# A change to a kernel

A Trainium2 kernel in raw Bass. Each change is traced through the code before it is run; then its result is given, and at the end why.

## The inputs

From the reference program:

~~~python
kernel_name = 'mk_gnn_preln_d2_gnn_r8_c069a6'
~~~

The reference program's inputs, by name, type and shape:

~~~text
x: float32 [6250, 256]
src: int32 [106250]
dst: int32 [106250]
edge_attr_4: float32 [106250, 4]
edge_attr_8: float32 [106250, 8]
edge_weight1: float32 [106250, 1]
node_vec1: float32 [6250, 1]
L0_gnn_Wq: float32 [256, 256]
L0_gnn_bq: float32 [256]
L0_gnn_Wk: float32 [256, 256]
L0_gnn_bk: float32 [256]
L0_gnn_Wv: float32 [256, 256]
L0_gnn_bv: float32 [256]
L0_gnn_Wo: float32 [256, 256]
L0_gnn_bo: float32 [256]
L1_gnn_sc_w0: float32 [64, 64]
L1_gnn_sc_w1: float32 [64, 64]
L1_gnn_lin1_w0: float32 [64, 64]
L1_gnn_lin1_w1: float32 [64, 64]
L1_gnn_fc_w1: float32 [8, 64]
L1_gnn_fc_w2: float32 [64, 256]
L1_gnn_lin2_w00: float32 [64, 64]
L1_gnn_lin2_w01: float32 [64, 64]
L1_gnn_lin2_w10: float32 [64, 64]
L1_gnn_lin2_w11: float32 [64, 64]
~~~

## The kernel

This version passes the check below. Parts that the changes do not touch are left out, as marked.

~~~python
import math
from contextlib import ExitStack
import concourse.bass as bass
from concourse import mybir
F32 = mybir.dt.float32
I32 = mybir.dt.int32
U32 = mybir.dt.uint32
ALU = mybir.AluOpType
ACT = mybir.ActivationFunctionType
AX_X = mybir.AxisListType.X
P = 128
N_NODES = 6250
N_EDGES = 106250
EMBED = 256
HEADS = 8
HDIM = EMBED // HEADS
MUL = 64
SCALARS = 8
EPS = 1e-5
TILES = 8
CHUNK = TILES * P
CHUNKS = -(-N_EDGES // CHUNK)
EDGE_TILES = CHUNKS * TILES
E_PAD = CHUNKS * CHUNK
NODE_TILES = 2 * (-(-(N_NODES + P) // (2 * P)))
N_PAD = NODE_TILES * P
HALF = TILES // 2
ROWS = 88
AGG0 = 3
MSG = HEADS + EMBED
AGG1 = 5
BLOCK_AT = (0, P, EMBED, EMBED + P, EMBED + P + MUL)
NEG = -1e30
UNROLL = 4
def build(nc, a):
    with ExitStack() as whole:
        s_turn = [whole.enter_context(nc.semaphore(f"s_turn_{e}")) for e in ("pool", "pe")]
        kv_table = nc.dram_tensor("kv_table", [N_PAD, 2 * EMBED], F32).ap()
        q_table = nc.dram_tensor("q_table", [N_PAD, EMBED], F32).ap()
        y_table = nc.dram_tensor("y_table", [N_PAD, EMBED], F32).ap()
        skip_table = nc.dram_tensor("skip_table", [N_PAD, EMBED], F32).ap()
        dst_rows = nc.dram_tensor("dst_rows", [P, EDGE_TILES], F32).ap()
        new_rows = nc.dram_tensor("new_rows", [P, EDGE_TILES], F32).ap()
        s_io = whole.enter_context(nc.semaphore("s_io"))
        K = Constants(nc, whole)
        K.turn_pe = s_turn[1]
        load_constants(nc, a, K, dst_rows, new_rows)
        nodes_before_attention(nc, a, K, kv_table, q_table)
        with ExitStack() as one:
            acc = one.enter_context(nc.sbuf_tensor("attn_sum", [ROWS, AGG0, N_PAD], F32))
            attention_edges(nc, a, K, acc, kv_table, q_table, dst_rows, new_rows, s_turn, 4, 64, 4)
            nodes_between(nc, a, K, acc, y_table, skip_table)
        with ExitStack() as two:
            acc = two.enter_context(nc.sbuf_tensor("conv_sum", [P, AGG1, N_PAD], F32))
            convolution_edges(nc, a, K, acc, y_table, s_turn, 4, 64)
            nodes_after(nc, a, K, acc, skip_table)
class Constants:
    def __init__(self, nc, ctx):
        def sb(name, shape, dt=F32):
            return ctx.enter_context(nc.sbuf_tensor(name, shape, dt))
        self.ident = sb("ident", [P, P])
        self.iota = sb("iota", [P, P])
        self.place = sb("place", [HEADS, AGG0, ROWS])
        self.dst_rel = sb("dst_rel", [P, EDGE_TILES])
        self.node_at = sb("node_at", [P, EDGE_TILES // 4])
        self.first = sb("first", [1, EDGE_TILES // 4], I32)
class Count:
    def __init__(self, eng, sem):
        self.eng, self.sem, self.n = eng, sem, 0
    def __call__(self, ins):
        self.n += 1
        ins.then_inc(self.sem, 1)
        self.eng.wait_ge(self.sem, self.n)
def wait_then(eng, sem, value, turn):
    eng.wait_ge(sem, value)
    eng.sem_inc(turn, 1)
def load_constants(nc, a, K, dst_rows, new_rows):
    GROUPS = EDGE_TILES // 4
    with ExitStack() as ctx:
        def sb(name, shape, dt=F32):
            return ctx.enter_context(nc.sbuf_tensor(name, shape, dt))
# ... lines 82 to 85 left out
        lin = sb("lin", [P, EDGE_TILES + 1])
        new = sb("new_line", [P, EDGE_TILES])
        part = sb("part", [P, 1])
        s_in = ctx.enter_context(nc.semaphore("s_in"))
        s_v = ctx.enter_context(nc.semaphore("s_prep"))
        s_out = ctx.enter_context(nc.semaphore("s_prep_out"))
        block = ctx.enter_context(nc.Block())
        @block.sync
        def _(sp):
            for dst, src in ((dst_t[:, :], a["dst_tile"]), (first_t[:, :], a["first"].to_broadcast([P, GROUPS])),
                             (lin_i[:, :], a["dst_line"]), (K.ident[:, :], a["ident"]),
                             (K.iota[:, :], a["iota"].to_broadcast([P, P])), (K.place[:, :, :], a["place"]),
                             (K.first[:, :], a["first"]), (part[:, :], a["part"])):
                sp.dma_start(dst, src).then_inc(s_in, 16)
            sp.wait_ge(s_v, 7)
            sp.dma_start(dst_rows, lin[:, 1:EDGE_TILES + 1]).then_inc(s_out, 16)
            sp.dma_start(new_rows, new[:, :]).then_inc(s_out, 16)
            sp.wait_ge(s_out, 32)
        @block.vector
        def _(v):
            step = Count(v, s_v)
            v.wait_ge(s_in, 16 * 8)
            step(v.tensor_copy(first_f[:, :], first_t[:, :]))
            step(v.tensor_copy(lin[:, :], lin_i[:, :]))
            step(v.tensor_tensor(K.dst_rel[:, :].rearrange("p (g t) -> p g t", t=4),
                                 dst_t[:, :].rearrange("p (g t) -> p g t", t=4),
                                 first_f[:, :].unsqueeze(2).to_broadcast([P, GROUPS, 4]), ALU.subtract))
            step(v.tensor_scalar(K.node_at[:, :], first_f[:, :], part[:, 0:1], None, ALU.add))
            step(v.tensor_tensor(new[:, :], lin[:, 1:EDGE_TILES + 1], lin[:, 0:EDGE_TILES], ALU.not_equal))
            step(v.tensor_scalar(new[:, :], new[:, :], NEG, None, ALU.mult))
            step(v.tensor_copy(part[:, :], part[:, :]))
def layer_stats(v, stats, mean, rstd, tmp, step):
    cnt = EMBED
    me, mo = stats[:, :, 1], stats[:, :, 4]
    step(v.tensor_tensor(mean[:, :], me, mo, ALU.add))
    step(v.tensor_scalar(mean[:, :], mean[:, :], 0.5, None, ALU.mult))
    step(v.tensor_tensor(tmp[:, :], me, mo, ALU.subtract))
    step(v.tensor_tensor(tmp[:, :], tmp[:, :], tmp[:, :], ALU.mult))
    step(v.tensor_tensor(rstd[:, :], stats[:, :, 2], stats[:, :, 5], ALU.add))
    step(v.tensor_scalar(rstd[:, :], rstd[:, :], 1.0 / cnt, EPS, ALU.mult, ALU.add))
    step(v.scalar_tensor_tensor(out=rstd[:, :], in0=tmp[:, :], scalar=0.25, in1=rstd[:, :],
                                op0=ALU.mult, op1=ALU.add))
class NodePass:
    def __init__(self, nc, ctx, name, K, x_sb, w_sb, width):
        def sb(n, shape):
            return ctx.enter_context(nc.sbuf_tensor(f"{name}_{n}", shape, F32))
        def sem(n):
            return ctx.enter_context(nc.semaphore(f"{name}_{n}"))
# ... lines 134 to 138 left out
        self.ps_t = [ctx.enter_context(nc.psum_tensor(f"{name}_turned{i}", [P, 2, P], F32)) for i in range(2)]
        self.ps_m = [ctx.enter_context(nc.psum_tensor(f"{name}_prod{i}", [P, 512 * -(-width // 512)], F32))
# ... lines 141 to 146 left out
    def statistics(self, v, step):
        with v.Fori(0, NODE_TILES) as i:
            v.bn_stats(self.stats[:, bass.ds(i, 1), :].rearrange("p a s -> p (a s)"),
                       self.x_sb[:, bass.ds(i, 1), :].rearrange("p a s -> p (a s)")).then_inc(self.s_stat, 1)
        v.wait_ge(self.s_stat, NODE_TILES)
        layer_stats(v, self.stats, self.shift, self.scale, self.tmp, step)
        v.sem_inc(self.s_var, 1)
        v.wait_ge(self.s_root, 1)
        step(v.reciprocal(self.scale[:, :], self.scale[:, :]))
        step(v.scalar_tensor_tensor(out=self.shift[:, :], in0=self.shift[:, :], scalar=-1.0,
                                    in1=self.scale[:, :], op0=ALU.mult, op1=ALU.mult))
        v.sem_inc(self.s_norm, 1)
    def scalar(self, act):
        act.wait_ge(self.s_var, 1)
        act.activation(self.scale[:, :], self.scale[:, :], ACT.Sqrt).then_inc(self.s_root, 1)
        act.wait_ge(self.s_norm, 1)
        def relu(j, s):
            act.activation(self.h[:, s, :], self.x_sb[:, bass.ds(j, 1), :].rearrange("p a f -> p (a f)"),
                           ACT.Relu, bias=self.shift[:, bass.ds(j, 1)],
                           scale=self.scale[:, bass.ds(j, 1)]).then_inc(self.s_h, 1)
        def copy(j, s, rounds):
            act.wait_ge(self.s_turned, j + 1)
            act.wait_ge(self.s_prod[s], rounds)
            act.activation(self.hT[:, s, :, :], self.ps_t[s][:, :, :], ACT.Copy).then_inc(self.s_copied, 1)
# ... lines 171 to 181 left out
    def tensor(self, pe):
        def turn(j, s):
            pe.wait_ge(self.s_h, j + 1)
            for c in range(2):
                mm = pe.transpose(self.ps_t[s][:, c, :], self.h[:, s, c * P:(c + 1) * P], self.K.ident[:, :])
            mm.then_inc(self.s_turned, 1)
        def project(j, s, rounds):
            pe.wait_ge(self.s_copied, j + 1)
            pe.wait_ge(self.s_taken[s], rounds)
            for n in range(0, self.width, 512):
                m = min(self.width, n + 512)
                for c in range(2):
                    mm = pe.matmul(self.ps_m[s][:, n:m], self.hT[:, s, c, :], self.w_sb[:, c, n:m],
                                   start=c == 0, stop=c == 1)
            mm.then_inc(self.s_prod[s], 1)
        turn(0, 0)
        with pe.Fori(0, NODE_TILES // 2 - 1) as i:
# ... lines 199 to 205 left out
def nodes_before_attention(nc, a, K, kv_table, q_table):
    WID = 3 * EMBED
    with ExitStack() as ctx:
        def sb(name, shape, dt=F32):
            return ctx.enter_context(nc.sbuf_tensor(name, shape, dt))
        def sem(name):
            return ctx.enter_context(nc.semaphore(name))
# ... lines 213 to 216 left out
        N = NodePass(nc, ctx, "pre", K, x_sb, w_sb, WID)
# ... lines 218 to 223 left out
        def _(sp):
            sp.dma_start(x_sb[:, 0:h, :], x_d[:, 0:h, :]).then_inc(s_x, 16)
            sp.dma_start(x_sb[:, h:NODE_TILES, :], x_d[:, h:NODE_TILES, :]).then_inc(s_x, 16)
            sp.dma_start(w_sb[:, :, :], a["wqkv"]).then_inc(s_w, 16)
            sp.dma_start(b_sb[:, :], a["bqkv"].to_broadcast([P, WID])).then_inc(s_w, 16)
            with sp.Fori(0, h) as i:
                for s in range(2):
                    sp.wait_ge(N.s_taken[s], i + 1)
                    row = bass.ds((2 * i + s) * P, P)
                    sp.dma_start(kv_table[row, :], o_sb[:, s, 0:2 * EMBED]).then_inc(s_stored[s], 16)
                    sp.dma_start(q_table[row, :], o_sb[:, s, 2 * EMBED:WID]).then_inc(s_stored[s], 16)
            for s in range(2):
                sp.wait_ge(s_stored[s], 32 * h)
        @block.vector
        def _(v):
            step = Count(v, N.s_step)
            v.wait_ge(s_w, 32)
            step(v.tensor_scalar(w_sb[:, :, 2 * EMBED:WID], w_sb[:, :, 2 * EMBED:WID], HDIM ** -0.5, None, ALU.mult))
            step(v.tensor_scalar(b_sb[:, 2 * EMBED:WID], b_sb[:, 2 * EMBED:WID], HDIM ** -0.5, None, ALU.mult))
            v.sem_inc(s_scaled, 1)
            v.wait_ge(s_x, 32)
            N.statistics(v, step)
            with v.Fori(0, h) as i:
                for s in range(2):
                    v.wait_ge(N.s_prod[s], i + 1)
                    v.wait_ge(s_stored[s], 32 * i)
                    v.tensor_tensor(o_sb[:, s, :], N.ps_m[s][:, 0:WID], b_sb[:, :],
                                    ALU.add).then_inc(N.s_taken[s], 1)
        @block.scalar
        def _(act):
            N.scalar(act)
        @block.tensor
        def _(pe):
            pe.wait_ge(s_scaled, 1)
            N.tensor(pe)
def attention_edges(nc, a, K, acc, kv_table, q_table, dst_rows, new_rows, s_turn, per, W, R):
    GR = TILES // per
    turn_pool, turn_pe = s_turn
    with ExitStack() as ctx:
        def sb(name, shape, dt=F32):
            return ctx.enter_context(nc.sbuf_tensor(name, shape, dt))
        def sem(name):
            return ctx.enter_context(nc.semaphore(name))
        def psum(name, shape):
            return ctx.enter_context(nc.psum_tensor(name, shape, F32))
        kv = sb("kv", [P, R, TILES, 2 * EMBED])
        idx = sb("idx", [P, R, TILES], I32)
        rows = sb("rows", [W, 2, CHUNK])
        new = sb("new", [HEADS, 2, CHUNK])
        qw = sb("qw", [W, 2, GR, EMBED])
        sel = sb("sel", [P, 2, TILES, W])
        selT = sb("selT", [W, CHUNK])
        prod = sb("prod", [P, 2, HALF, EMBED])
        score = sb("score", [P, 2, TILES * HEADS])
        top = sb("top", [HEADS, 2, CHUNK])
        diff = sb("diff", [P, TILES * HEADS])
        msg = sb("msg", [P, TILES, MSG])
        fall = sb("fall", [HEADS, 1])
        fade = sb("fade", [HEADS, 1])
        ps_q = [psum(f"ps_q{h}", [P, HALF, EMBED]) for h in range(2)]
        ps_s = psum("ps_s", [P, CHUNK])
        ps_a = [psum(f"ps_a{g}", [P, 512]) for g in range(2)]
        ps_top = ps_a[1][:, 448:512]
        ps_fade = ps_a[1][0:ROWS, 400:400 + AGG0]
        s_idx = [sem(f"s_idx{r}") for r in range(R)]
        s_kv = [sem(f"s_kv{r}") for r in range(R)]
        s_kv_used = [sem(f"s_kv_used{r}") for r in range(R)]
        s_rows = [sem(f"s_rows{u}") for u in range(2)]
        s_rows_used = [sem(f"s_rows_used{u}") for u in range(2)]
        (s_zero, s_selT, s_sel, s_q, s_mul, s_score, s_scoreT, s_run, s_top, s_diff, s_fall, s_fade,
         s_fadeR, s_exp, s_faded, s_msg, s_agg, s_sum) = (sem("s_" + n) for n in (
             "zero", "selT", "sel", "q", "mul", "score", "scoreT", "run", "top", "diff", "fall", "fade",
             "fadeR", "exp", "faded", "msg", "agg", "sum"))
        block = ctx.enter_context(nc.Block())
        U = UNROLL
        src_d = a["src_line"]
        dst_d = dst_rows.rearrange("p t -> (p t)").rearrange("(a n) -> a n", a=1)
        new_d = new_rows.rearrange("p t -> (p t)").rearrange("(a n) -> a n", a=1)
        NG4 = EDGE_TILES // 4
        @block.sync
        def _(sp):
            with sp.Fori(0, CHUNKS // U) as i:
                for m in range(U):
                    c, r, u, k = U * i + m, m % R, m % 2, i * (U // 2) + m // 2
                    sp.wait_ge(s_kv[r], (i * (U // R) + m // R) * 16 * TILES)
                    sp.dma_start(idx[:, r, :], src_d[bass.ds(c, 1), :, :].rearrange("a p t -> p (a t)")
                                 ).then_inc(s_idx[r], 16)
                    sp.wait_ge(s_rows_used[u], k)
                    col = bass.ds(c * CHUNK, CHUNK)
                    sp.dma_start(rows[:, u, :], dst_d[:, col].to_broadcast([W, CHUNK])).then_inc(s_rows[u], 16)
                    sp.dma_start(new[:, u, :], new_d[:, col].to_broadcast([HEADS, CHUNK])).then_inc(s_rows[u], 16)
                    for g in range(GR):
                        n0 = sp.value_load(K.first[0:1, bass.ds(c * GR + g, 1)], min_val=0, max_val=N_NODES)
                        sp.dma_start(qw[:, u, g, :], q_table[bass.ds(n0, W), :]).then_inc(s_rows[u], 16)
        @block.gpsimd
        def _(gp):
            with gp.Fori(0, CHUNKS // U) as i:
                for m in range(U):
                    r, k = m % R, i * (U // R) + m // R
                    wait_then(gp, s_idx[r], 16 * (k + 1), turn_pool)
                    wait_then(gp, s_kv_used[r], k, turn_pool)
                    for t in range(TILES):
                        gp.indirect_dma_start(kv[:, r, t, :], None, kv_table,
                                              bass.IndirectOffsetOnAxis(ap=idx[:, r, t:t + 1].bitcast(U32), axis=0)
                                              ).then_inc(s_kv[r], 16)
        @block.vector
        def _(v):
            v.memset(acc[:, :, :], 0.0).then_inc(s_zero, 1)
            v.memset(top[:, 1, CHUNK - 1:CHUNK], NEG).then_inc(s_zero, 1)
            v.wait_ge(s_zero, 2)
            def select(c, u, k):
                v.wait_ge(s_rows[u], 16 * (2 + GR) * (k + 1))
                for g in range(GR):
                    e = per * P
                    v.tensor_scalar(selT[:, g * e:(g + 1) * e], rows[:, u, g * e:(g + 1) * e],
                                    K.node_at[0:W, bass.ds(c * GR + g, 1)], None, ALU.is_equal).then_inc(s_selT, 1)
                v.tensor_tensor(sel[:, u, :, :], K.iota[:, 0:W].unsqueeze(1).to_broadcast([P, TILES, W]),
                                K.dst_rel[:, bass.ds(c * TILES, TILES)].unsqueeze(2).to_broadcast([P, TILES, W]),
                                ALU.is_equal).then_inc(s_sel, 1)
            def scores(c, r, u, k):
                v.wait_ge(s_kv[r], 16 * TILES * (k + 1))
                for h in range(2):
                    v.wait_ge(s_q, 2 * c + h + 1)
                    v.tensor_tensor(prod[:, h, :, :], kv[:, r, h * HALF:(h + 1) * HALF, 0:EMBED],
                                    ps_q[h][:, :, :], ALU.mult).then_inc(s_mul, 1)
                for h in range(2):
                    v.wait_ge(s_mul, 2 * c + h + 1)
                    v.tensor_reduce(score[:, u, h * HALF * HEADS:(h + 1) * HALF * HEADS],
                                    prod[:, h, :, :].rearrange("p t (h d) -> p (t h) d", d=HDIM),
                                    AX_X, ALU.add).then_inc(s_score, 1)
            def weigh(c, u):
                v.wait_ge(s_fadeR, c + 1)
                v.wait_ge(s_exp, c)
                v.tensor_tensor(diff[:, :], score[:, u, :], ps_top, ALU.subtract).then_inc(s_diff, 1)
            def run(c, u):
                v.wait_ge(s_scoreT, c + 1)
                v.wait_ge(s_top, c)
                v.tensor_tensor_scan(top[:, u, :], new[:, u, :], ps_s[0:HEADS, :], top[:, 1 - u, CHUNK - 1:CHUNK],
                                     ALU.add, ALU.max).then_inc(s_run, 1)
            def spread(c, u):
                v.wait_ge(s_run, c + 1)
                v.tensor_tensor_scan(top[:, u, CHUNK - 2::-1], new[:, u, CHUNK - 1:0:-1], top[:, u, CHUNK - 2::-1],
                                     top[:, u, CHUNK - 1:CHUNK], ALU.add, ALU.max).then_inc(s_top, 1)
                v.wait_ge(s_top, c + 1)
                v.wait_ge(s_fade, c)
                v.tensor_scalar(fall[:, :], top[:, 1 - u, CHUNK - 1:CHUNK], top[:, u, 0:1], 0.0,
                                ALU.subtract, ALU.min).then_inc(s_fall, 1)
                v.sem_inc(s_rows_used[u], 1)
            def messages(c, r):
                v.wait_ge(s_exp, c + 1)
                for h in range(2):
                    t = slice(h * HALF, (h + 1) * HALF)
                    ins = v.tensor_tensor(msg[:, t, HEADS:MSG].rearrange("p t (h d) -> p t h d", d=HDIM),
                                          kv[:, r, t, EMBED:2 * EMBED].rearrange("p t (h d) -> p t h d", d=HDIM),
                                          msg[:, t, 0:HEADS].unsqueeze(3).to_broadcast([P, HALF, HEADS, HDIM]),
                                          ALU.mult)
                    ins.then_inc(s_msg, 1)
                v.wait_ge(s_msg, 2 * c + 2)
                v.sem_inc(s_kv_used[r], 1)
            def first(c, g):
                return v.value_load(K.first[0:1, bass.ds(c * GR + g, 1)], min_val=0, max_val=N_NODES)
            def fade_sums(c):
                n0 = first(c, 0)
                v.wait_ge(s_sum, GR * c)
                v.tensor_tensor(acc[:, :, bass.ds(n0, 1)], acc[:, :, bass.ds(n0, 1)], ps_fade.unsqueeze(2),
                                ALU.mult).then_inc(s_faded, 1)
                v.wait_ge(s_faded, c + 1)
            def sums(c):
                for g in range(GR):
                    n0 = first(c, g)
                    v.wait_ge(s_agg, GR * c + g + 1)
                    v.wait_ge(s_sum, GR * c + g)
                    v.tensor_tensor(acc[:, :, bass.ds(n0, W)], acc[:, :, bass.ds(n0, W)],
                                    ps_a[g % 2][0:ROWS, 0:AGG0 * W].rearrange("p (k w) -> p k w", w=W),
                                    ALU.add).then_inc(s_sum, 1)
            def chunk(c, j, i):
                r, u, k = j % R, j % 2, i * (U // 2) + (j // 2)
                rk = i * (U // R) + j // R
                if c is not None:
                    select(c, u, k)
                b, br, bu = (c - 1) if c is not None else CHUNKS - 1, (j - 1) % R, (j - 1) % 2
                late = not isinstance(c, int) or c > 0
                if late:
                    weigh(b, bu)
                    fade_sums(b)
                if c is not None:
                    scores(c, r, u, rk)
                if late:
                    messages(b, br)
                if c is not None:
                    run(c, u)
                if late:
                    sums(b)
                if c is not None:
                    spread(c, u)
            walk(v, chunk)
        @block.scalar
        def _(act):
            def chunk(c, j, i):
                b = (c - 1) if c is not None else CHUNKS - 1
                if not isinstance(c, int) or c > 0:
                    act.wait_ge(s_diff, b + 1)
                    act.wait_ge(s_agg, GR * b)
                    act.activation(msg[:, :, 0:HEADS], diff[:, :].rearrange("p (t h) -> p t h", h=HEADS),
                                   ACT.Exp).then_inc(s_exp, 1)
                if c is not None:
                    act.wait_ge(s_fall, c + 1)
                    act.wait_ge(s_fadeR, c)
                    act.activation(fade[:, :], fall[:, :], ACT.Exp).then_inc(s_fade, 1)
            walk(act, chunk)
        @block.tensor
        def _(pe):
            def chunk(c, j, i):
                u, k = j % 2, i * (U // 2) + (j // 2)
                if c is not None:
                    pe.wait_ge(s_rows[u], 16 * (2 + GR) * (k + 1))
                    for h in range(2):
                        pe.wait_ge(s_selT, GR * c + (h + 1) * GR // 2)
                        if not isinstance(c, int) or c > 0:
                            pe.wait_ge(s_mul, 2 * c - 1 + h)
                        for t in range(h * HALF, (h + 1) * HALF):
                            mm = pe.matmul(ps_q[h][:, t - h * HALF, :], selT[:, t * P:(t + 1) * P],
                                           qw[:, u, t // per, :], start=True, stop=True)
                        mm.then_inc(s_q, 1)
                    pe.wait_ge(s_score, 2 * c + 2)
                    pe.wait_ge(s_run, c)
                    for t in range(TILES):
                        mm = pe.transpose(ps_s[0:HEADS, t * P:(t + 1) * P],
                                          score[:, u, t * HEADS:(t + 1) * HEADS], K.ident[:, :])
                    mm.then_inc(s_scoreT, 1)
                b, bu = (c - 1) if c is not None else CHUNKS - 1, (j - 1) % 2
                if not isinstance(c, int) or c > 0:
                    for g in range(GR):
                        pe.wait_ge(s_msg, 2 * b + (1 if (g + 1) * per <= HALF else 2))
                        pe.wait_ge(s_sum, GR * b + max(g - 1, 0))
                        if g == 1:
                            pe.wait_ge(s_faded, b + 1)
                        out = ps_a[g % 2][0:ROWS, 0:AGG0 * W].rearrange("p (k w) -> p k w", w=W)
                        for t in range(g * per, (g + 1) * per):
                            for m in range(AGG0):
                                mm = pe.matmul(out[:, m, :], msg[:, t, m * ROWS:(m + 1) * ROWS], sel[:, bu, t, :],
                                               start=t == g * per and m == 0, stop=t == (g + 1) * per - 1,
                                               skip_group_check=True)
                        mm.then_inc(s_agg, 1)
                if c is not None:
                    wait_then(pe, s_top, c + 1, turn_pe)
                    if not isinstance(c, int) or c > 0:
                        wait_then(pe, s_sum, GR * c, turn_pe)
                        wait_then(pe, s_diff, c, turn_pe)
                    for t in range(TILES):
                        mm = pe.transpose(ps_top[:, t * HEADS:(t + 1) * HEADS], top[:, u, t * P:(t + 1) * P],
                                          K.ident[0:HEADS, 0:HEADS])
                    wait_then(pe, s_fade, c + 1, turn_pe)
                    for m in range(AGG0):
                        mm = pe.matmul(ps_fade[:, m:m + 1], K.place[:, m, :], fade[:, :], start=True, stop=True)
                    mm.then_inc(s_fadeR, 1)
            walk(pe, chunk)
def walk(eng, chunk):
    chunk(0, 0, 0)
    with eng.Fori(0, CHUNKS // UNROLL - 1) as i:
        for j in range(1, UNROLL + 1):
            chunk(UNROLL * i + j, j, i)
    last = CHUNKS // UNROLL - 1
    for j in range(1, UNROLL):
        chunk(UNROLL * last + j, j, last)
    chunk(None, UNROLL, last)
def nodes_between(nc, a, K, acc, y_table, skip_table):
    WID = 2 * EMBED
    with ExitStack() as ctx:
        def sb(name, shape, dt=F32):
            return ctx.enter_context(nc.sbuf_tensor(name, shape, dt))
        def sem(name):
            return ctx.enter_context(nc.semaphore(name))
# ... lines 497 to 503 left out
        N = NodePass(nc, ctx, "mid", K, x_sb, w_sb, WID)
# ... lines 505 to 514 left out
        def _(sp):
            sp.dma_start(x_sb[:, :, :], a["x"].rearrange("(i p) f -> p i f", p=P)).then_inc(s_x, 16)
            for dst, src in ((w_sb[:, :, :], a["wys"]), (wo[:, :, :], a["wo"]), (nv[:, :], a["nv"]),
                             (bo[:, :], a["bo"].to_broadcast([P, EMBED]))):
                sp.dma_start(dst, src).then_inc(s_w, 16)
            with sp.Fori(0, h) as i:
                for s in range(2):
                    sp.wait_ge(N.s_taken[s], i + 1)
                    sp.dma_start(y_table[bass.ds((2 * i + s) * P, P), :], y_sb[:, s, :]).then_inc(s_stored[s], 16)
                    sp.dma_start(skip_table[bass.ds((2 * i + s) * P, P), :],
                                 x_sb[:, bass.ds(2 * i + s, 1), :].rearrange("p a f -> p (a f)")
                                 ).then_inc(s_stored[s], 16)
            for s in range(2):
                sp.wait_ge(s_stored[s], 32 * h)
        @block.vector
        def _(v):
            step = Count(v, N.s_step)
            step(v.tensor_scalar(acc[0:HEADS, 0, :], acc[0:HEADS, 0, :], 1e-15, None, ALU.max))
            v.reciprocal(acc[0:HEADS, 0, :], acc[0:HEADS, 0, :]).then_inc(s_recip, 1)
            v.wait_ge(s_recip, 1)
            v.wait_ge(s_w, 64)
            step(v.tensor_scalar(w_sb[:, :, 0:EMBED], w_sb[:, :, 0:EMBED], MUL ** -0.5, None, ALU.mult))
            step(v.tensor_scalar(w_sb[:, :, EMBED:WID], w_sb[:, :, EMBED:WID],
                                 math.sin(math.pi / 8.0) * MUL ** -0.5, None, ALU.mult))
            v.sem_inc(s_scaled, 1)
            v.wait_ge(s_x, 16)
            def normalise(j, s):
                v.wait_ge(s_spread, j + 1)
                v.tensor_tensor(mean_v[:, s, :, :], acc[:, :, bass.ds(j * P, P)],
                                ps_r[s][0:ROWS, 0:AGG0 * P].rearrange("p (k n) -> p k n", n=P),
                                ALU.mult).then_inc(s_mean, 1)
            def add(j, s):
                row = x_sb[:, bass.ds(j, 1), :].rearrange("p a f -> p (a f)")
                v.wait_ge(s_out, j + 1)
                v.tensor_tensor(row, row, ps_o[s][:, :, :].rearrange("p a b -> p (a b)"), ALU.add).then_inc(s_added, 1)
            normalise(0, 0)
            with v.Fori(0, h - 1) as i:
                for s in range(2):
                    normalise(2 * i + s + 1, 1 - s)
                    add(2 * i + s, s)
            normalise(NODE_TILES - 1, 1)
            add(NODE_TILES - 2, 0)
            add(NODE_TILES - 1, 1)
            v.wait_ge(s_added, NODE_TILES)
            step(v.tensor_tensor(x_sb[:, :, :], x_sb[:, :, :],
                                 bo[:, :].unsqueeze(1).to_broadcast([P, NODE_TILES, EMBED]), ALU.add))
            N.statistics(v, step)
            with v.Fori(0, h) as i:
                for s in range(2):
                    j = 2 * i + s
                    row = x_sb[:, bass.ds(j, 1), :].rearrange("p a f -> p (a f)")
                    v.wait_ge(N.s_prod[s], i + 1)
                    v.wait_ge(s_stored[s], 32 * i)
                    v.tensor_scalar(y_sb[:, s, :], N.ps_m[s][:, 0:EMBED], nv[:, bass.ds(j, 1)], None,
                                    ALU.mult).then_inc(s_y, 1)
                    v.wait_ge(s_y, j + 1)
                    v.scalar_tensor_tensor(out=row, in0=N.ps_m[s][:, EMBED:WID], scalar=nv[:, bass.ds(j, 1)],
                                           in1=row, op0=ALU.mult, op1=ALU.add).then_inc(N.s_taken[s], 1)
        @block.scalar
        def _(act):
            N.scalar(act)
        @block.tensor
        def _(pe):
            pe.wait_ge(s_w, 64)
            pe.wait_ge(s_recip, 1)
            pe.wait_ge(s_scaled, 1)
            def spread(j, s):
                pe.sem_inc(K.turn_pe, 1)
                for k in range(AGG0):
                    mm = pe.matmul(ps_r[s][0:ROWS, k * P:(k + 1) * P], K.place[:, k, :],
                                   acc[0:HEADS, 0, bass.ds(j * P, P)], start=True, stop=True)
                mm.then_inc(s_spread, 1)
            def out(j, s):
                pe.wait_ge(s_mean, j + 1)
                for k in range(AGG0):
                    mm = pe.matmul(ps_o[s][:, :, :].rearrange("p a b -> p (a b)"), mean_v[:, s, k, :], wo[:, k, :],
                                   start=k == 0, stop=k == AGG0 - 1)
                mm.then_inc(s_out, 1)
            spread(0, 0)
            with pe.Fori(0, h - 1) as i:
                for s in range(2):
                    pe.wait_ge(s_added, 2 * i)
                    spread(2 * i + s + 1, 1 - s)
                    out(2 * i + s, s)
            pe.wait_ge(s_added, NODE_TILES - 2)
            spread(NODE_TILES - 1, 1)
            out(NODE_TILES - 2, 0)
            out(NODE_TILES - 1, 1)
            N.tensor(pe)
def convolution_edges(nc, a, K, acc, y_table, s_turn, per, W):
    GR = EDGE_TILES // per
    U = 4
    with ExitStack() as ctx:
        def sb(name, shape, dt=F32):
            return ctx.enter_context(nc.sbuf_tensor(name, shape, dt))
        def sem(name):
            return ctx.enter_context(nc.semaphore(name))
        def psum(name, shape):
            return ctx.enter_context(nc.psum_tensor(name, shape, F32))
# ... lines 614 to 634 left out
        block = ctx.enter_context(nc.Block())
        turn_pool, turn_pe = s_turn
        @block.sync
        def _(sp):
            for dst, src in ((ea[:, :, :], a["ea"]), (fc1[:, :], a["fc1"]), (fc2[:, :, :], a["fc2"])):
                sp.dma_start(dst, src).then_inc(s_in, 16)
            def load(i):
                for m in range(U):
                    r = m // 2
                    if m % 2 == 0:
                        for k in range(2):
                            sp.wait_ge(s_y[m + k], i * 16 * per)
                        sp.dma_start(idx[:, r, :],
                                     a["src_line"][bass.ds(2 * i + r, 1), :, :].rearrange("a p t -> p (a t)")
                                     ).then_inc(s_idx[r], 16)
                    if not isinstance(i, int):
                        sp.wait_ge(s_hid, U * i + m - U + 1)
                    sp.dma_start(es[:, m, :], a["es"][bass.ds(U * i + m, 1), :, :].rearrange("a k n -> k (a n)")
                                 ).then_inc(s_es[m], 16)
            load(0)
            with sp.Fori(1, GR // U) as i:
                load(i)
        @block.gpsimd
        def _(gp):
            def gather(i):
                for m in range(U):
                    if m % 2 == 0:
                        wait_then(gp, s_idx[m // 2], 16 * (i + 1), turn_pool)
                    if not isinstance(i, int):
                        wait_then(gp, s_msg, U * i + m - U + 1, turn_pool)
                    for t in range(per):
                        q = (m % 2) * per + t
                        gp.indirect_dma_start(y[:, m, t, :], None, y_table,
                                              bass.IndirectOffsetOnAxis(ap=idx[:, m // 2, q:q + 1].bitcast(U32), axis=0)
                                              ).then_inc(s_y[m], 16)
            gather(0)
            with gp.Fori(1, GR // U) as i:
                gather(i)
        @block.vector
        def _(v):
            step = Count(v, s_prep)
            v.memset(acc[:, :, :], 0.0).then_inc(s_zero, 1)
            v.wait_ge(s_in, 48)
            step(v.tensor_scalar(fc2[:, :, :], fc2[:, :, :], 1.679 * MUL ** -0.5, None, ALU.mult))
            v.wait_ge(s_zero, 1)
            def messages(g, r, i):
                u = r % 2
                v.tensor_tensor(sel[:, u, :, :], K.iota[:, 0:W].unsqueeze(1).to_broadcast([P, per, W]),
                                K.dst_rel[:, bass.ds(g * per, per)].unsqueeze(2).to_broadcast([P, per, W]),
                                ALU.is_equal).then_inc(s_sel, 1)
                v.wait_ge(s_sel, g + 1)
                v.tensor_tensor(sel_ax[:, u, :, :, :],
                                sel[:, u, :, :].unsqueeze(2).to_broadcast([P, per, 3, W]),
                                ea[:, bass.ds(g * per, per), 1:4].unsqueeze(3).to_broadcast([P, per, 3, W]),
                                ALU.mult).then_inc(s_ax, 1)
                v.wait_ge(s_y[r], 16 * per * (i + 1))
                v.wait_ge(s_w, g + 1)
                y0 = y[:, r, :, 0:MUL]
                y1 = y[:, r, :, MUL:EMBED].rearrange("p t (c f) -> p t c f", c=3)
                v.tensor_tensor(msg[:, u, :, EMBED + MUL:].rearrange("p t (c f) -> p t c f", f=MUL)[:, :, 0:3:2, :],
                                ps_cb[u][:, :, 0:MUL].unsqueeze(2).to_broadcast([P, per, 2, MUL]),
                                y0.unsqueeze(2).to_broadcast([P, per, 2, MUL]), ALU.mult)
                v.tensor_tensor(msg[:, u, :, EMBED:].rearrange("p t (c f) -> p t c f", f=MUL)[:, :, 0:5:2, :],
                                ps_cb[u][:, :, MUL:P].unsqueeze(2).to_broadcast([P, per, 3, MUL]), y1, ALU.mult)
                v.wait_ge(s_ad, g + 1)
                v.tensor_tensor(msg[:, u, :, 0:MUL], w_ad[:, u, :, 0:MUL], y0, ALU.mult)
                v.tensor_tensor(msg[:, u, :, MUL:EMBED].rearrange("p t (c f) -> p t c f", c=3),
                                w_ad[:, u, :, MUL:P].unsqueeze(2).to_broadcast([P, per, 3, MUL]), y1,
                                ALU.mult).then_inc(s_msg, 1)
            def sums(g, j, i):
                u = j % 2
                n0 = v.value_load(K.first[0:1, bass.ds(g, 1)], min_val=0, max_val=N_NODES)
                v.wait_ge(s_agg, g + 1)
                v.wait_ge(s_sum[1 - u], 2 * i + (j + 1) // 2)
                v.tensor_tensor(acc[:, :, bass.ds(n0, W)], acc[:, :, bass.ds(n0, W)],
                                ps_a[u][:, 0:AGG1 * W].rearrange("p (k w) -> p k w", w=W),
                                ALU.add).then_inc(s_sum[u], 1)
            def group(g, j, i):
                if g is not None:
                    messages(g, j % U, i + j // U)
                if not isinstance(g, int) or g > 0:
                    sums(g - 1 if g is not None else GR - 1, j - 1, i)
            walk_groups(v, group, GR)
        @block.scalar
        def _(act):
            def silu(g, u):
                act.wait_ge(s_hid, g + 1)
                act.activation(hid[:, u, :], ps_h[u][:, 0:2 * P], ACT.Silu, scale=SCALARS ** -0.5).then_inc(s_silu, 1)
            def group(g, j, i):
                if g is None:
                    return
                if not isinstance(g, int) or g < GR - 1:
                    silu(g + 1, (j + 1) % 2)
                act.wait_ge(s_w, g + 1)
                u = j % 2
                for t in range(per):
                    ins = act.activation(w_ad[:, u, t, :], ps_ad[u][:, t, :], ACT.Copy,
                                         scale=ea[:, bass.ds(g * per + t, 1), 0:1].rearrange("p a b -> p (a b)"))
                ins.then_inc(s_ad, 1)
            act.wait_ge(s_in, 48)
            silu(0, 0)
            walk_groups(act, group, GR)
        @block.tensor
        def _(pe):
            def hidden(g, r, i):
                wait_then(pe, s_es[r], 16 * (i + 1), turn_pe)
                pe.matmul(ps_h[r % 2][:, 0:2 * P], fc1[:, :], es[:, r, :], start=True, stop=True).then_inc(s_hid, 1)
            def group(g, j, i):
                u = j % 2
                if g is not None:
                    if not isinstance(g, int) or g < GR - 1:
                        hidden(g + 1, (j + 1) % U, i + (j + 1) // U)
                    pe.wait_ge(s_silu, g + 1)
                    if not isinstance(g, int) or g > 1:
                        pe.wait_ge(s_msg, g - 1)
                    for t in range(per):
                        for q, out in enumerate((ps_ad[u], ps_cb[u])):
                            mm = pe.matmul(out[:, t, :], hid[:, u, (t % 2) * P:(t % 2 + 1) * P],
                                           fc2[:, t // 2, q * P:(q + 1) * P], start=True, stop=True)
                    mm.then_inc(s_w, 1)
                if not isinstance(g, int) or g > 0:
                    b, bu = (g - 1) if g is not None else GR - 1, (j - 1) % 2
                    pe.wait_ge(s_msg, b + 1)
                    pe.wait_ge(s_sum[bu], 2 * i + (j - 1) // 2)
                    out = ps_a[bu][:, 0:AGG1 * W].rearrange("p (k w) -> p k w", w=W)
                    for t in range(per):
                        for m in range(AGG1):
                            at = BLOCK_AT[m]
                            mm = pe.matmul(out[:, m, :], msg[:, bu, t, at:at + P],
                                           sel[:, bu, t, :] if m < 2 else sel_ax[:, bu, t, m - 2, :], start=t == 0 and m == 0, stop=t == per - 1,
                                           skip_group_check=True)
                    mm.then_inc(s_agg, 1)
            pe.wait_ge(s_in, 48)
            pe.wait_ge(s_prep, 1)
            hidden(0, 0, 0)
            walk_groups(pe, group, GR)
def walk_groups(eng, group, n):
    group(0, 0, 0)
    with eng.Fori(0, n // 4 - 1) as i:
        for j in range(1, 5):
            group(4 * i + j, j, i)
    last = n // 4 - 1
    for j in range(1, 4):
        group(4 * last + j, j, last)
    group(None, 4, last)
def nodes_after(nc, a, K, acc, skip_table):
    with ExitStack() as ctx:
        def sb(name, shape, dt=F32):
            return ctx.enter_context(nc.sbuf_tensor(name, shape, dt))
        def sem(name):
            return ctx.enter_context(nc.semaphore(name))
# ... lines 786 to 789 left out
        ps = [ctx.enter_context(nc.psum_tensor(f"ps_f{s}", [P, 512], F32)) for s in range(2)]
# ... lines 791 to 795 left out
        def _(sp):
            sp.dma_start(w_sb[:, :, :], a["wfin"].rearrange("k p f -> p k f")).then_inc(s_w, 16)
            sp.dma_start(nv[:, :], a["nv"]).then_inc(s_w, 16)
            sp.dma_start(x_sb[:, :, :], skip_table.rearrange("(i p) f -> p i f", p=P)).then_inc(s_x, 16)
            with sp.Fori(0, h) as i:
                for s in range(2):
                    j = 2 * i + s
                    sp.wait_ge(s_fin, j + 1)
                    sp.dma_start(a["out"][bass.ds(j * P, P), :],
                                 x_sb[:, bass.ds(j, 1), :].rearrange("p a f -> p (a f)")).then_inc(s_out, 16)
            sp.wait_ge(s_out, 16 * NODE_TILES)
        @block.vector
        def _(v):
            scale = math.cos(math.pi / 8.0) / math.sqrt(2 * MUL) / math.sqrt(20.0)
            v.wait_ge(s_w, 32)
            v.tensor_scalar(w_sb[:, 0:2, :], w_sb[:, 0:2, :], scale, None, ALU.mult).then_inc(s_scaled, 1)
            for low, m, f in ((True, slice(2, 4), scale / math.sqrt(3.0)), (False, slice(2, 4), scale),
                              (True, slice(4, 5), scale), (False, slice(4, 5), scale / math.sqrt(3.0))):
                q = slice(0, MUL) if low else slice(MUL, P)
                v.tensor_scalar(w_sb[q, m, :], w_sb[q, m, :], f, None, ALU.mult).then_inc(s_scaled, 1)
            v.wait_ge(s_x, 16)
            with v.Fori(0, h) as i:
                for s in range(2):
                    j = 2 * i + s
                    row = x_sb[:, bass.ds(j, 1), :].rearrange("p a f -> p (a f)")
                    v.wait_ge(s_prod[s], i + 1)
                    v.scalar_tensor_tensor(out=row, in0=ps[s][:, 0:EMBED], scalar=nv[:, bass.ds(j, 1)], in1=row,
                                           op0=ALU.mult, op1=ALU.add).then_inc(s_fin, 1)
        @block.scalar
        def _(act):
            with act.Fori(0, h) as i:
                for s in range(2):
                    act.wait_ge(s_prod[s], i)
                    act.activation(own[:, s, :, :], acc[:, :, bass.ds((2 * i + s) * P, P)], ACT.Copy).then_inc(s_own, 1)
        @block.tensor
        def _(pe):
            pe.wait_ge(s_scaled, 5)
            with pe.Fori(0, h) as i:
                for s in range(2):
                    pe.wait_ge(s_own, 2 * i + s + 1)
                    pe.wait_ge(s_fin, 2 * i)
                    for k in range(AGG1):
                        mm = pe.matmul(ps[s][:, 0:EMBED], own[:, s, k, :], w_sb[:, k, :], start=k == 0, stop=k == AGG1 - 1)
                    mm.then_inc(s_prod[s], 1)
def kernel(**inputs):
    import numpy as np
# ... lines 842 to 845 left out
    def rows(x, n, value=0):
        return np.concatenate([x, np.full((n - x.shape[0],) + x.shape[1:], value, x.dtype)])
    def by_tile(x):
        return np.ascontiguousarray(np.swapaxes(x.reshape(EDGE_TILES, P, *x.shape[1:]), 0, 1))
# ... lines 850 to 857 left out
    wqkv = np.concatenate([L0["Wk"].T, L0["Wv"].T, L0["Wq"].T], 1).reshape(2, P, 3 * EMBED).transpose(1, 0, 2)
    wo = np.concatenate([np.zeros((HEADS, EMBED), f), L0["Wo"].T]).reshape(AGG0, ROWS, EMBED).transpose(1, 0, 2)
    wys = np.zeros((EMBED, 2 * EMBED), f)
    wfin = np.zeros((AGG1, P, EMBED), f)
# ... lines 862 to 864 left out
    for c in range(3):
# ... lines 866 to 868 left out
        low, high = slice(0, MUL), slice(MUL, P)
        wfin[2 + c, low if c == 2 else high, MUL + c::3] = L1["lin2_w10"]
        wfin[2 + c, high if c == 2 else low, :MUL] = L1["lin2_w01"]
    wys = wys.reshape(2, P, 2 * EMBED).transpose(1, 0, 2)
    fc1 = np.zeros((2 * SCALARS, P), f)
# ... lines 874 to 876 left out
    fc2[:MUL, 0] = fc2[MUL:, 1] = np.concatenate(part, 1)
    place = np.zeros((HEADS, AGG0 * ROWS), f)
    for h in range(HEADS):
        place[h, h] = 1.0
        place[h, HEADS + h * HDIM:HEADS + (h + 1) * HDIM] = 1.0
    arrays = {
        "x": rows(d["x"], N_PAD),
        "src_line": src.reshape(CHUNKS, TILES, P).transpose(0, 2, 1),
        "dst_tile": by_tile(dst),
        "dst_line": np.lib.stride_tricks.sliding_window_view(ext, EDGE_TILES + 1)[::EDGE_TILES],
# ... lines 887 to 889 left out
        "part": np.arange(P, dtype=f)[:, None],
        "place": place.reshape(HEADS, AGG0, ROWS),
        "wqkv": wqkv, "bqkv": np.concatenate([L0["bk"], L0["bv"], L0["bq"]])[None],
        "wo": wo, "bo": L0["bo"][None], "wys": wys, "wfin": wfin, "fc1": fc1, "fc2": fc2,
# ... lines 894 to 899 left out
    for n, x in arrays.items():
        x = np.ascontiguousarray(x)
        feed["in_" + n] = x
        aps[n] = nc.dram_tensor("in_" + n, x.shape, mybir.dt.from_np(x.dtype), kind="ExternalInput").ap()
    aps["out"] = nc.dram_tensor("out", (N_PAD, EMBED), F32, kind="ExternalOutput").ap()
# ... lines 905 to 908 left out
~~~

## The check

Each version is built for the chip and then run in the instruction-level simulator with its race detector on. The run must end, and the outputs must be finite and agree with the reference within bounds. A version can fail by a data race, a semaphore race, a deadlock, NaN or inf, wrong values, a read of memory that it has not written, or a refusal by the build. The simulator fills memory that was never written with NaN and refuses most reads of bytes that still belong to an earlier tile. The race detector takes semaphore waits and drains, with what follows from them, as order. Queue order serves between TensorE's matmuls and transposes, except in the row-tile case below; on another engine it does not order a compute instruction's write after an earlier compute instruction's read, whatever the distance. It also counts as data races, when nothing orders them, two engines on one PSUM bank and 32-partition quadrant, reads included; two matmuls from different row tiles of one tiling mode into one bank and quadrant; and two Pool instructions in which different Q7 cores both read or both write the same 16 partitions, the cores being counted from each operand's start partition. A wait on an engine's compute instruction covers its earlier compute instructions. Most reads of SBUF or PSUM bytes last written under another tensor's name are refused, padding included.

## Change 1, to the kernel above

~~~diff
--- before.py
+++ after.py
@@ -290,6 +290,8 @@
         s_kv_used = [sem(f"s_kv_used{r}") for r in range(R)]
         s_rows = [sem(f"s_rows{u}") for u in range(2)]
         s_rows_used = [sem(f"s_rows_used{u}") for u in range(2)]
+        s_new = [sem(f"s_new{u}") for u in range(2)]
+        s_new_used = [sem(f"s_new_used{u}") for u in range(2)]
         (s_zero, s_selT, s_sel, s_q, s_mul, s_score, s_scoreT, s_run, s_top, s_diff, s_fall, s_fade,
          s_fadeR, s_exp, s_faded, s_msg, s_agg, s_sum) = (sem("s_" + n) for n in (
              "zero", "selT", "sel", "q", "mul", "score", "scoreT", "run", "top", "diff", "fall", "fade",
@@ -311,7 +313,8 @@
                     sp.wait_ge(s_rows_used[u], k)
                     col = bass.ds(c * CHUNK, CHUNK)
                     sp.dma_start(rows[:, u, :], dst_d[:, col].to_broadcast([W, CHUNK])).then_inc(s_rows[u], 16)
-                    sp.dma_start(new[:, u, :], new_d[:, col].to_broadcast([HEADS, CHUNK])).then_inc(s_rows[u], 16)
+                    sp.wait_ge(s_new_used[u], k)
+                    sp.dma_start(new[:, u, :], new_d[:, col].to_broadcast([HEADS, CHUNK])).then_inc(s_new[u], 16)
                     for g in range(GR):
                         n0 = sp.value_load(K.first[0:1, bass.ds(c * GR + g, 1)], min_val=0, max_val=N_NODES)
                         sp.dma_start(qw[:, u, g, :], q_table[bass.ds(n0, W), :]).then_inc(s_rows[u], 16)
@@ -331,12 +334,14 @@
             v.memset(acc[:, :, :], 0.0).then_inc(s_zero, 1)
             v.memset(top[:, 1, CHUNK - 1:CHUNK], NEG).then_inc(s_zero, 1)
             v.wait_ge(s_zero, 2)
-            def select(c, u, k):
-                v.wait_ge(s_rows[u], 16 * (2 + GR) * (k + 1))
+            def select_turned(c, u, k):
+                v.wait_ge(s_rows[u], 16 * (1 + GR) * (k + 1))
+                v.wait_ge(s_q, 2 * c)
                 for g in range(GR):
                     e = per * P
                     v.tensor_scalar(selT[:, g * e:(g + 1) * e], rows[:, u, g * e:(g + 1) * e],
                                     K.node_at[0:W, bass.ds(c * GR + g, 1)], None, ALU.is_equal).then_inc(s_selT, 1)
+            def select(c, u):
                 v.tensor_tensor(sel[:, u, :, :], K.iota[:, 0:W].unsqueeze(1).to_broadcast([P, TILES, W]),
                                 K.dst_rel[:, bass.ds(c * TILES, TILES)].unsqueeze(2).to_broadcast([P, TILES, W]),
                                 ALU.is_equal).then_inc(s_sel, 1)
@@ -355,8 +360,9 @@
                 v.wait_ge(s_fadeR, c + 1)
                 v.wait_ge(s_exp, c)
                 v.tensor_tensor(diff[:, :], score[:, u, :], ps_top, ALU.subtract).then_inc(s_diff, 1)
-            def run(c, u):
+            def run(c, u, k):
                 v.wait_ge(s_scoreT, c + 1)
+                v.wait_ge(s_new[u], 16 * (k + 1))
                 v.wait_ge(s_top, c)
                 v.tensor_tensor_scan(top[:, u, :], new[:, u, :], ps_s[0:HEADS, :], top[:, 1 - u, CHUNK - 1:CHUNK],
                                      ALU.add, ALU.max).then_inc(s_run, 1)
@@ -368,7 +374,7 @@
                 v.wait_ge(s_fade, c)
                 v.tensor_scalar(fall[:, :], top[:, 1 - u, CHUNK - 1:CHUNK], top[:, u, 0:1], 0.0,
                                 ALU.subtract, ALU.min).then_inc(s_fall, 1)
-                v.sem_inc(s_rows_used[u], 1)
+                v.sem_inc(s_new_used[u], 1)
             def messages(c, r):
                 v.wait_ge(s_exp, c + 1)
                 for h in range(2):
@@ -399,23 +405,26 @@
             def chunk(c, j, i):
                 r, u, k = j % R, j % 2, i * (U // 2) + (j // 2)
                 rk = i * (U // R) + j // R
+                b, br, bu = (c - 1) if c is not None else CHUNKS - 1, (j - 1) % R, (j - 1) % 2
+                first_one, last_one = isinstance(c, int) and c == 0, isinstance(c, int) and c == CHUNKS - 1
+                if first_one:
+                    select_turned(0, 0, 0)
+                if c is not None and not last_one:
+                    select_turned(c + 1, 1 - u, i * (U // 2) + (j + 1) // 2)
                 if c is not None:
-                    select(c, u, k)
-                b, br, bu = (c - 1) if c is not None else CHUNKS - 1, (j - 1) % R, (j - 1) % 2
-                late = not isinstance(c, int) or c > 0
-                if late:
+                    select(c, u)
+                if not first_one:
                     weigh(b, bu)
                     fade_sums(b)
                 if c is not None:
                     scores(c, r, u, rk)
-                if late:
+                if not first_one:
                     messages(b, br)
                 if c is not None:
-                    run(c, u)
-                if late:
+                    run(c, u, k)
+                    spread(c, u)
+                if not first_one:
                     sums(b)
-                if c is not None:
-                    spread(c, u)
             walk(v, chunk)
         @block.scalar
         def _(act):
@@ -433,18 +442,25 @@
             walk(act, chunk)
         @block.tensor
         def _(pe):
+            def queries(c, u, k):
+                pe.wait_ge(s_rows[u], 16 * (1 + GR) * (k + 1))
+                for h in range(2):
+                    pe.wait_ge(s_selT, GR * c + (h + 1) * GR // 2)
+                    if not isinstance(c, int) or c > 0:
+                        pe.wait_ge(s_mul, 2 * c - 1 + h)
+                    for t in range(h * HALF, (h + 1) * HALF):
+                        mm = pe.matmul(ps_q[h][:, t - h * HALF, :], selT[:, t * P:(t + 1) * P],
+                                       qw[:, u, t // per, :], start=True, stop=True)
+                    mm.then_inc(s_q, 1)
+                wait_then(pe, s_q, 2 * c + 2, turn_pe)
+                pe.sem_inc(s_rows_used[u], 1)
             def chunk(c, j, i):
-                u, k = j % 2, i * (U // 2) + (j // 2)
+                u = j % 2
+                if isinstance(c, int) and c == 0:
+                    queries(0, 0, 0)
                 if c is not None:
-                    pe.wait_ge(s_rows[u], 16 * (2 + GR) * (k + 1))
-                    for h in range(2):
-                        pe.wait_ge(s_selT, GR * c + (h + 1) * GR // 2)
-                        if not isinstance(c, int) or c > 0:
-                            pe.wait_ge(s_mul, 2 * c - 1 + h)
-                        for t in range(h * HALF, (h + 1) * HALF):
-                            mm = pe.matmul(ps_q[h][:, t - h * HALF, :], selT[:, t * P:(t + 1) * P],
-                                           qw[:, u, t // per, :], start=True, stop=True)
-                        mm.then_inc(s_q, 1)
+                    if not isinstance(c, int) or c < CHUNKS - 1:
+                        queries(c + 1, 1 - u, i * (U // 2) + (j + 1) // 2)
                     pe.wait_ge(s_score, 2 * c + 2)
                     pe.wait_ge(s_run, c)
                     for t in range(TILES):
@@ -679,6 +695,7 @@
             v.wait_ge(s_zero, 1)
             def messages(g, r, i):
                 u = r % 2
+            def select(c, u):
                 v.tensor_tensor(sel[:, u, :, :], K.iota[:, 0:W].unsqueeze(1).to_broadcast([P, per, W]),
                                 K.dst_rel[:, bass.ds(g * per, per)].unsqueeze(2).to_broadcast([P, per, W]),
                                 ALU.is_equal).then_inc(s_sel, 1)
~~~

### Trace

1. The hunks in order.
 - New semaphores `s_new[2]` and `s_new_used[2]`.
 - Sync: the `new` DMA waits on `s_new_used[u]` and increments `s_new[u]`. `s_rows[u]` now gets 1 + GR = 3 DMAs per chunk.
 - Vector: `select_turned` writes `selT` after `s_rows` and `s_q`; `select` writes only `sel`.
 - `run` gains `k` and a wait on `s_new[u]`.
 - `spread` increments `s_new_used[u]` instead of `s_rows_used[u]`.
 - Vector `chunk`: `select_turned` runs one chunk ahead, and `spread` precedes `sums`.
 - TensorE: `queries` runs one chunk ahead, into `ps_q[0..1]`, and increments `s_rows_used[u]`.
 - Last hunk, in `convolution_edges`: a line `def select(c, u):` is inserted after `u = r % 2` in `messages`.

2. Counts of `s_rows`. With per = 4, TILES = 8, GR = 2, each chunk puts `rows` and two `qw` DMAs on `s_rows[u]`, which is 48. The waits are `16 * (1 + GR) * (k + 1)`, so 48, 96 and so on. The next use of the slot is issued after `sp.wait_ge(s_rows_used[u], k)`. TensorE increments that only after its own full wait and after `s_selT` has shown that the vector wait passed. No partial completions of two rounds mix.

3. Counts of `s_new`. One DMA per slot use, waited as `16 * (k + 1)` in `run`. Does the refill overtake the scans? `spread` waits `s_top, c + 1` before `v.sem_inc(s_new_used[u], 1)`, and that scan is the last reader of `new[:, u]`. The refill is held by that count.

4. Is `rows` refilled while the vector engine reads it? `queries` waits `s_selT` for `GR * c + 2` at h = 1, which covers both `tensor_scalar` reads. Then `wait_then(pe, s_q, 2 * c + 2, turn_pe)` shows that the matmuls reading `qw` have finished, and only then comes `pe.sem_inc(s_rows_used[u], 1)`. Both buffers are covered.

5. `selT` has one copy. `select_turned(c + 1, ...)` waits `s_q >= 2 * (c + 1)`, so `queries(c)` has finished with it. First trip: `select_turned(0)` waits 0, and `select_turned(1)` waits 2, which `queries(0)` supplies without needing `s_mul`. That closes both order and progress.

6. `ps_q` is rewritten a chunk early. `queries(c + 1)` waits `s_mul >= 2(c+1) - 1 + h`, hence 2c+1 for h = 0 and 2c+2 for h = 1, the products of `scores(c)`. For c = 0 these are 1 and 2. Each `ps_q[h]` is 4 × 256 fp32 = 4 KiB, two banks, so writing `ps_q[0]` while VectorE reads `ps_q[1]` uses different banks. The Trainium skill's PSUM page counts collisions by bank and quadrant, and none arises here.

7. Slot indices. In the loop, c = 4i + j, and the call passes `1 - u` and `2i + (j + 1) // 2`. For i = 3, j = 4: c = 16, c + 1 = 17, slot 1, k = 6 + 2 = 8 = 17 // 2. CHUNKS is 104, and the last chunk with work is the Python int 4·25 + 3 = 103. `last_one` and `c < CHUNKS - 1` both skip the look-ahead there. With `c` None, only the late part runs.

8. Does the new order deadlock in attention? TensorE chunk c first needs `scores(c)`'s products. VectorE reaches those after `weigh(c-1)`, which needs `s_fadeR >= c` from the end of TensorE chunk c-1. `run(c)` needs `s_scoreT`, issued right after `queries(c + 1)` and the `s_score`/`s_run` waits. `spread(c)` needs `s_fade >= c`, given by the scalar engine after `s_fall >= c`. `sums(c-1)` needs `s_agg`, whose matmuls wait on `s_msg` and `s_faded`, both already issued. The sync engine's wait for chunk c+1 needs `spread(c-1)` and `queries(c-1)`, both from earlier trips. Progress holds.

9. Reuse after moving `spread` before `sums`. `spread(c)` writes `top[:, u]`, last transposed by TensorE for c-2. `weigh(c-1)` waited `s_fadeR >= c`, issued after those transposes. `select(c)` rewrites `sel[:, u]` read by the aggregation of c-2, and `sums(c-2)` waited on its `s_agg` in the preceding vector chunk. The `ps_top` transposes still wait `s_sum >= GR * c` and `s_diff >= c`, so the bank of `ps_a[1]` is free. Attention shows no fault.

10. The last hunk. After it, `messages(g, r, i)` has the single statement `u = r % 2`. The `sel` and `sel_ax` products, the waits on `s_y`, `s_w` and `s_ad`, and the `msg` multiplies now form the body of a sibling function `select(c, u)`. Its free names `g`, `r`, `i` would matter only when called. Is it called? Vector `group` calls `messages(g, j % U, i + j // U)` and then `sums`; neither calls `select`. Python accepts the definition, so tracing does not stop there.

11. Consequences by hand. In the convolution block the vector engine issues the `acc` memset, the `fc2` scaling and the waits. `group(0, 0, 0)` then issues nothing. At j = 1, i = 0, `sums(0, 0, 0)` waits `v.wait_ge(s_agg, 1)`. TensorE runs `hidden(0)`, `hidden(1)` and the group 0 products (`s_w` = 1). In the first loop trip it issues `hidden(2)`, waits `s_silu >= 2` and `s_msg >= 0`, and issues the group 1 products. Then `pe.wait_ge(s_msg, b + 1)` with b = 0 asks for 1.

12. Who increments `s_msg`? In printed code only the last multiply, now inside the uncalled `select`. It stays 0. `s_agg` follows that wait, so it stays 0 and VectorE is held too. The pool engine stops at `wait_then(gp, s_msg, ...)` with value 1 on trip i = 1, and the scalar engine stops at `s_hid >= 4`. All queues are stuck.

13. Could a race or an unwritten read come before the stop? The matmuls reading `msg` and `sel` lie behind the `s_msg` wait and never execute. ScalarE rewrites `hid[:, 0]` for group 2 after `s_w >= 1`, so TensorE has finished reading it. Sync reloads `es[:, m]` only after `s_hid`. `w_ad` is written once per slot before the stop. Nothing earlier fails. Some allocations there are left out, but they cannot supply an `s_msg` increment.

14. Weighing: the attention rework is closed by `s_q`, `s_mul`, `s_rows_used` and `s_new_used`. The fault in the convolution is certain on every schedule: `s_msg` has no issued increment while TensorE, VectorE and the pool engine depend on it. The forecast is a hang in the convolution phase.

Verdict before the run: it deadlocks (chance of passing: 2 in 100).

### Result

The version deadlocked.

~~~text
DeadlockException: Deadlock detected!
simulate(): machine quiescent with 6 timeline(s) still parked — deadlock:
  The program has branches, so an instruction said to be still to come may never run.
  Core 0: PE is stuck at I-3293 (RegisterAlu, just before kernel.py:780): c_msg (Sem205) is 0 and must be >= 1. Nothing found on this core adds to it.
  Core 0: PL is stuck at I-2799 (EventSemaphore, just before kernel.py:683): c_msg (Sem205) is 0 and must be >= 1. Nothing found on this core adds to it.
  Core 0: ACT is stuck at I-3103 (Activation, kernel.py:739): c_hid (Sem199) is 3 and must be >= 4. PE I-3274 (Matmult, kernel.py:758) adds 1 on each pass of its loop, and PE is stuck in that loop at I-3293; 5 more instructions would add to it.
  Core 0: SP is stuck at I-3896 (FusedRegOps, just before kernel.py:668): c_hid (Sem199) is 3 and must be >= 4. PE I-3274 (Matmult, kernel.py:758) adds 1 on each pass of its loop, and PE is stuck in that loop at I-3293; 5 more instructions would add to it.
  Core 0: DVE is stuck at I-2893 (RegisterAlu, just before kernel.py:726): c_agg (Sem206) is 0 and must be >= 1. PE I-3314 (Matmult, kernel.py:780) would add 1, but comes 20 instructions after I-3293, where PE is stuck; 7 more instructions would add to it.
~~~

## Trying a fix

Steps 10 to 12 found this fault: the inserted `def select(c, u):` takes over the body of `messages`. Hence `c_msg` (Sem205) is 0 for PE and PL, `c_agg` is 0 for DVE, and `c_hid` stops at 3 for ACT and SP. Removing that line restores every `s_msg` increment.

~~~diff
--- before.py
+++ after.py
@@ -696,5 +696,4 @@
             def messages(g, r, i):
                 u = r % 2
-            def select(c, u):
                 v.tensor_tensor(sel[:, u, :, :], K.iota[:, 0:W].unsqueeze(1).to_broadcast([P, per, W]),
                                 K.dst_rel[:, bass.ds(g * per, per)].unsqueeze(2).to_broadcast([P, per, W]),
~~~

The convolution's vector code is again the passing kernel's, so each call of `messages` issues its products and the `s_msg` increment that TensorE and the pool engine await. The attention look-ahead stays whole. The remaining risk is a fault there that the hang kept from being reported, but the waits on `s_q`, `s_mul`, `s_new_used` and `s_rows_used` cover every reuse, and the failing run had already left that phase. Chance of passing: 94 in 100.

The patched version passed the check.

The pass confirms the cause and shows that the attention rework completes and agrees with the reference in the simulator; the patched version was not run on a chip. The patch cures the fault by deleting one stray line, and gives up nothing. The forecast's "cover every reuse" is too wide: by step 9, `top` and `ps_top` also rest on `s_fadeR`, `s_sum` and `s_diff`, and `sel` on `s_agg`.

## Why change 1 failed

The deciding rule comes from the code: a wait for a count that its semaphore has not yet reached needs an increment that is issued, and Python accepts a nested function that nothing calls. Before the change, the products and their `.then_inc(s_msg, 1)` belonged to `messages`, which `group` calls for each group. A chip would hang too, since the Trainium skill's page on debugging hangs names unsatisfiable semaphore waits as a usual cause; not run.

The trace in hindsight. The forecast was right. Step 10 decided it by asking whether the new `select` is called, and steps 11 and 12 followed the missing increment to the other queues. The patched version keeps the attention rework of steps 2 to 9, so its pass settles the doubts there as far as the check reaches. Step 13 mentioned left-out allocations, and the result does not depend on them.

To carry over. When a hunk inserts a `def` line in the middle of an existing nested function, list which statements move into the new body and whether anything calls it. Then look for waits elsewhere on semaphores that only those statements increment.
